# A change to a kernel

A Trainium2 kernel in raw Bass. Each change is traced through the code before it is run; then its result is given, and at the end why.

## The kernel

This version passes the check below. Parts that the changes do not touch are left out, as marked.

~~~python
from contextlib import ExitStack
import concourse.bass as bass
from concourse import mybir
ALU = mybir.AluOpType
ACT = mybir.ActivationFunctionType
F32 = mybir.dt.float32
I32 = mybir.dt.int32
BF16 = mybir.dt.bfloat16
F16 = mybir.dt.float16
AX_X = mybir.AxisListType.X
ds = bass.ds
P = 128
D = 64
T = 8
GE = P * T
W = 40
RING = 3
NP = 125
BLK = 5
CN = NP * BLK
BC = BLK * D
WT = 7
BATCH = 22
DRING = BATCH // 2
PAIRS = BATCH // 2
# ... lines 26 to 43 stand in the diff
    assert count % unroll == 0
    longest = max(lag for lag, _ in stages)
    alone = alone or -(-max(longest, 1) // unroll) * unroll
    def step(c, s):
        for lag, body in stages:
            if not isinstance(c, int) or 0 <= c - lag < count:
                body(c - lag, (s - lag) % unroll)
    for c in range(alone):
        step(c, c % unroll)
    if between:
        between()
    with eng.Fori(alone // unroll, count // unroll) as turn:
# ... lines 56 to 61 stand in the diff
        eng.wait_ge(sem, (g + 1) * each)
def build(nc, x, src, dst, edge_attr, edge_weight, w1, b1, w2, b2, u1, c1, u2, c2, out):
    N = x.shape[0]
    E = src.shape[0]
    NB = N // NP
    CHUNKS = NB // BLK
    FULL = E // GE
    GROUPS = FULL + 1
    OVERLAP = FULL * GE - (E - GE)
    BATCHES = 35
    TILES = BATCHES * BATCH
    HALF = (GROUPS - TILES // T, TILES // T)
    REAL = HALF[1] * T
    NHI = -(-N // P)
# ... lines 76 to 80 left out
    table1 = nc.dram_tensor("table1", (N, D), F32, kind="Internal").ap()
    table2 = nc.dram_tensor("table2", (N, D), F32, kind="Internal").ap()
    with ExitStack() as ctx:
        def sb(name, shape, dt=F32):
            return ctx.enter_context(nc.sbuf_tensor(name, shape, dt))
        def psum(name, shape):
            return ctx.enter_context(nc.psum_tensor(name, shape, F32))
        def sem(name):
            return ctx.enter_context(nc.semaphore(name))
# ... lines 90 to 99 left out
        stages = sb("stages", [P, max(2 * BC, DRING * P // 2)])
# ... lines 101 to 103 left out
        hT = node_cols[0:D + 1, :]
        acc1 = nodes[0:D + 1, N:]
        late = sb("late", [P, N + W])
        acc2 = late[0:D, :]
        t_stage = sb("t_stage", [D + 1, 2, CN])
        early = late[:, 0:6 * GE].rearrange("g (k h e) -> g k h e", k=3, h=2)
        wgt_g = early[:, 0]
        dst_i = early[:, 1].bitcast(I32)
        src_i = early[:, 2].bitcast(I32)
        key_g = sb("key_g", [P, GE])
# ... lines 114 to 117 left out
        above = sb("above", [P, 2])
        bad_all = sb("bad_all", [P, 1])
        fast_f = sb("fast_f", [P, 1])
# ... lines 121 to 129 stand in the diff
        pre = rings[:, 2 * RING * T * D:3 * RING * T * D].rearrange("p (s t f) -> p s t f", s=RING, f=D)
        hid_end = 3 * RING * T * D + RING * T * (D + 1)
        hid = rings[:, 3 * RING * T * D:hid_end].rearrange("p (s t f) -> p s t f", s=RING, f=D + 1)
        rows = sb("rows", [P, RING, T, D])
        sq = rows[0:NP, 0:2, 0:BLK, :].rearrange("p s b f -> p s (b f)")
        row_all = rings[0:NP, 0:NB * D]
        adjacency = [nodes[:, 0:NHI * BATCH * WT].rearrange("p (h c) -> p h c", h=NHI),
                     rings[:, 0:NHI * BATCH * WT].rearrange("p (h c) -> p h c", h=NHI)]
        src_f = [key_g[0:HALF[0], :], rings[0:HALF[1], NB * D:NB * D + GE]]
        assert NB * D + GE <= 3 * RING * T * D
        d_key = rings[0:HALF[1], hid_end:hid_end + GE]
        d_hi = rings[0:HALF[1], hid_end + GE:hid_end + 2 * GE].bitcast(I32)
        assert hid_end + 2 * GE >= NHI * BATCH * WT
        t_base = sb("t_base", [HALF[1], T])
# ... lines 144 to 146 left out
        tile_row = sb("tile_row", [1, TILES], I32)
        tile_tab = sb("tile_tab", [P, 2 + PARTS, TILES])
        def by_turn(ap):
            return ap[:, 0:REAL].rearrange("p (g t) -> p t g", t=T)
        tile_key = tile_tab[:, 0, :]
        tile_lo = tile_tab[:, 1, :]
        tile_w = tile_tab[:, 2:, 0:REAL]
        key_bf = key_g[:, :].bitcast(BF16)
        tile_wb = key_bf[:, 0:REAL]
# ... lines 156 to 163 left out
        hot = sb("hot", [P, RING, T, W])
        key_now = sb("key_now", [P, RING, T])
        ident = sb("ident", [P, P])
        ones = sb("ones", [P, P])
# ... lines 168 to 173 left out
        w2u = sb("w2u", [D + 1, D])
        u1a = sb("u1a", [D + 1, D])
        u1b = sb("u1b", [D, D])
        u2_s = sb("u2_s", [D + 1, D])
        pair = [psum(f"pair{i}", [P, 2, 512]) for i in range(4)]
        def wide(slot):
            return pair[slot][0:D, :, :].rearrange("f b n -> f (b n)")[:, 0:BLK * P].rearrange(
                "f (b n) -> f b n", n=P)
# ... lines 182 to 190 left out
        consts_set = sem("consts_set")
# ... lines 192 to 195 left out
        t_hi_made = sem("t_hi_made")
        t_lo_made = sem("t_lo_made")
        w_split = sem("w_split")
# ... lines 199 to 203 left out
        tile_added = sem("tile_added")
        batch_added = sem("batch_added")
        pair_scaled = sem("pair_scaled")
# ... lines 207 to 213 stand in the diff
        key_kept = sem("key_kept")
        range_made = sem("range_made")
        bad_made = sem("bad_made")
# ... lines 217 to 231 left out
        h_staged = sem("h_staged")
        h_turned = sem("h_turned")
        hT_staged = sem("hT_staged")
# ... lines 235 to 243 stand in the diff
        pre_made = sem("pre_made")
        hid_made = sem("hid_made")
        hot_made = sem("hot_made")
        hot_weighed = sem("hot_weighed")
        acc_added = sem("acc_added")
        turn_made = sem("turn_made")
        group_done = sem("group_done")
        above_made = sem("above_made")
        bad_counted = sem("bad_counted")
        last_made = sem("last_made")
        key_moved = sem("key_moved")
        whot_made = sem("whot_made")
# ... lines 256 to 265 stand in the diff
        h2_staged = sem("h2_staged")
        t2_stored = [sem(f"t2_stored{s}") for s in range(2)]
        a_staged = sem("a_staged")
# ... lines 269 to 271 left out
        def build_banks(r):
            return pair[r % 2][:, :, 0:NHI * WT]
# ... lines 274 to 285 left out
        def gathered_wait(eng, g, slot, before):
            turns = -(-(before - slot) // RING) if before else 0
            if isinstance(g, int):
                eng.wait_ge(gathered[slot], (g // RING + 1 + turns) * 16 * T)
            else:
                eng.wait_ge(gathered[slot], ((g - slot) // RING + 1 + turns) * 16 * T)
# ... lines 292 to 294 left out
        def rest_of_half(eng, body):
            for g in range(RING * BATCHES, HALF[0]):
                body(g, g % RING)
        block = ctx.enter_context(nc.Block())
        @block.sync
        def _(sp):
# ... lines 301 to 304 left out
            def load_groups(tile, dram, loaded):
                sp.dma_start(tile[0:1, 0, :], dram[E - GE:E].rearrange("(o e) -> o e", o=1)).then_inc(loaded, 16)
                split = (HALF[0] - 1) * GE
                sp.dma_start(tile[1:HALF[0], 0, :],
                             dram[0:split].rearrange("(g e) -> g e", e=GE)).then_inc(loaded, 16)
                sp.dma_start(tile[0:HALF[1], 1, :],
                             dram[split:FULL * GE].rearrange("(g e) -> g e", e=GE)).then_inc(loaded, 16)
            load_groups(src_i, src, src_loaded)
# ... lines 313 to 319 stand in the diff
                wait_step(sp, t1_staged, c)
                sp.dma_start(blocks(table1, c), by_block(chunked(row_all, c))).then_inc(t1_stored[slot], 16)
# ... lines 322 to 329 stand in the diff
            steps(sp, CHUNKS, 2, store_t2)
            for s in range(2):
                sp.wait_ge(t2_stored[s], 16 * CHUNKS // 2)
            sp.dma_start(h2, table2[0:(NHI - 1) * P, :].rearrange("(h p) f -> p h f", p=P)).then_inc(h2_loaded, 16)
            sp.dma_start(h2_last[0:NLAST, :], table2[(NHI - 1) * P:N, :]).then_inc(h2_loaded, 16)
            def store_out(c, slot):
                wait_step(sp, out_staged, c)
                sp.dma_start(blocks(out, c), by_block(chunked(x_all, c))).then_inc(out_stored[slot], 16)
# ... lines 338 to 344 left out
        def _(pool):
# ... lines 346 to 358 left out
            for to, of in ((w1b2[0:D, 0:D], w1[D:2 * D, :]),
                           (w1b2[D:P, D:P], w1[D:2 * D, :]), (w2b[0:D, :], w2),
                           (w2b[D:D + 1, :], b2.rearrange("(o f) -> o f", o=1)),
                           (u1a[0:D, :], u1[0:D, :]), (u1b[:, :], u1[D:2 * D, :]), (u2_s[0:D, :], u2),
                           (u1a[D:D + 1, :], c1.rearrange("(o f) -> o f", o=1)),
                           (u2_s[D:D + 1, :], c2.rearrange("(o f) -> o f", o=1))):
                pool.dma_start(to, of).then_inc(par_loaded, 16)
            pool.iota(iota_key[:, :], [[1, NHI * WT]], base=0, channel_multiplier=0,
# ... lines 367 to 408 stand in the diff
                def body(c, slot):
                    wait_step(act, ln_cent, c + (n - 1) * CHUNKS)
                    act.activation(sq[:, slot, :], chunked(cent, c), ACT.Square).then_inc(ln_sq, 1)
                return body
            def root(n):
                def body(c, slot):
                    wait_step(act, ln_var, c + (n - 1) * CHUNKS)
# ... lines 416 to 424 stand in the diff
                wait_step(act, h_turned, c)
                wait_step(act, t1_made, c - 2)
                act.copy(t_stage[0:D, slot, :].rearrange("f (b n) -> f b n", n=NP), wide(slot)[:, :, 0:NP])
                act.copy(hT[0:D, ds(c * CN, CN)].rearrange("f (b n) -> f b n", n=NP),
                         wide(slot)[:, :, 0:NP]).then_inc(hT_staged, 1)
            def stage_t1(c, slot):
                wait_step(act, t1_made, c)
                act.copy(chunked(row_all, c), tall(slot)).then_inc(t1_staged, 1)
            def keep(k, to):
                h = k % 2
                g0, n = h * HALF[0], HALF[h]
                for q in range(2):
                    act.wait_ge(key_turned, 2 * k + q + 1)
                    act.copy(to[:, g0:g0 + n, 4 * q:4 * q + 4].rearrange("p g t -> p t g"),
                             pair[3][:, q, :].rearrange("p (t g) -> p t g", g=P)[:, :, 0:n]).then_inc(key_kept, 1)
            def keep_sources():
# ... lines 441 to 450 stand in the diff
                                pair[3][0:1, 1, h * P:h * P + HALF[h]])
# ... lines 452 to 484 stand in the diff
                    for k in (1, 2):
                        last = act.activation(hot_w[k][:, i % DRING, :], hot_eq[:, i % DRING, :], ACT.Copy,
                                              scale=tile_now[:, b, 2 + k, i:i + 1])
                last.then_inc(pair_scaled, 1)
            def dense_turn(j, b):
                for n in range(PAIRS):
                    r = j * PAIRS + n
                    if not isinstance(j, int) or r + 1 < BATCHES * PAIRS:
                        scale_pair((n + 1) % PAIRS, (b + (n + 1) // PAIRS) % 2, r + 1)
                    if n == 0 and (not isinstance(j, int) or j >= 2):
                        act.wait_ge(applied, j - 1)
# ... lines 496 to 504 stand in the diff
                for s in range(2):
                    act.wait_ge(t1_stored[s], 16 * CHUNKS // 2)
# ... lines 507 to 517 stand in the diff
                act.copy(t_stage[0:D, slot, :], acc2[:, ds(c * CN, CN)]).then_inc(a_staged, 1)
            steps(act, CHUNKS, 2, stage_a)
        @block.tensor
        def _(pe):
# ... lines 522 to 547 stand in the diff
            def turn_h(c, slot):
                wait_step(pe, h_staged, c)
                wait_step(pe, hT_staged, c - 2)
                hold()
                for b in range(BLK):
                    last = pe.transpose(wide(slot)[:, b, 0:NP], h_stage[:, slot, b * D:(b + 1) * D],
                                        ident[0:NP, 0:NP])
                last.then_inc(h_turned, 1)
            def make_t1(c, slot):
# ... lines 557 to 560 left out
                for b in range(BLK):
                    last = pe.matmul(tall(slot)[:, b * D:(b + 1) * D], t_stage[:, slot, b * NP:(b + 1) * NP],
# ... lines 563 to 571 left out
            pe.wait_ge(key_kept, 4)
            pe.wait_ge(bad_made, 3)
            pe.matmul(pair[3][:, 0, 0:3], ones[:, :], bad[:, :], start=True, stop=True).then_inc(bad_summed, 1)
            for h in range(2):
                pe.wait_ge(range_made, 3 * 2 + 1 + h)
                pe.transpose(pair[3][0:1, 1, h * P:h * P + HALF[h]], base[0:HALF[h], h:h + 1],
                             ident[0:HALF[h], 0:HALF[h]]).then_inc(base_turned, 1)
# ... lines 579 to 630 stand in the diff
                    last = pe.matmul(pair[2][0:D, b % 2, 0:BATCH * WT], of, adjacency[b % 2][:, hi, :],
                                     start=(hi == 0), stop=(hi == NHI - 1))
                return last
            def dense_turn(j, b):
                for n in range(PAIRS):
# ... lines 636 to 638 left out
                    for i in (2 * n, 2 * n + 1):
                        for k in range(PARTS):
                            last = pe.matmul(build_banks(b + n)[:, i % 2, :], hot_w[k][:, i % DRING, :],
                                             hot_key[:, i % DRING, :], start=(k == 0), stop=(k == PARTS - 1))
                    last.then_inc(pair_made, 1)
                    if not (isinstance(j, int) and j == 0):
                        if n == 0:
# ... lines 646 to 648 left out
                            else:
                                pe.wait_ge(batch_added, j - 1)
                        last = apply(1 - b, n * NHI // PAIRS, (n + 1) * NHI // PAIRS)
                        if n == PAIRS - 1:
                            last.then_inc(applied, 1)
                    if n in SUM_AFTER:
                        u = SUM_AFTER.index(n)
# ... lines 656 to 667 stand in the diff
                    pe.wait_ge(made, g_made * WINDOWS + k + 1)
                    product().then_inc(wseg_made, 1)
# ... lines 670 to 687 stand in the diff
                wait_step(pe, x1_made, c - 2)
                for b in range(BLK):
                    last = pe.matmul(tall(slot)[:, b * D:(b + 1) * D], t_stage[:, slot, b * NP:(b + 1) * NP],
                                     u2_s[:, :], start=True, stop=True)
                last.then_inc(up_made, 1)
            piped(pe, CHUNKS, 2, ((0, make_g), (1, make_up)))
            pe.wait_ge(x1_made, CHUNKS)
# ... lines 695 to 716 left out
        def _(dve):
            def centre(n):
                def body(c, slot):
                    k = c + (n - 1) * CHUNKS
                    dve.tensor_reduce(of_chunk(row_sum, c), by_block(chunked(x_all, c)), AX_X,
                                      ALU.add).then_inc(ln_sum, 1)
                    wait_step(dve, ln_sum, k)
                    dve.tensor_scalar(of_chunk(mean, c), of_chunk(row_sum, c), 1.0 / D, None,
                                      ALU.mult).then_inc(ln_mean, 1)
                    wait_step(dve, ln_mean, k)
                    dve.tensor_tensor(by_block(chunked(cent, c)), by_block(chunked(x_all, c)),
                                      spread(of_chunk(mean, c), D), ALU.subtract).then_inc(ln_cent, 1)
                return body
            def variance(n):
                def body(c, slot):
                    wait_step(dve, ln_sq, c + (n - 1) * CHUNKS)
                    dve.tensor_reduce(of_chunk(var, c), by_block(sq[:, slot, :]), AX_X, ALU.add).then_inc(ln_var, 1)
                return body
# ... lines 735 to 748 left out
            def keep(k, to):
                h = k % 2
                g0, n = h * HALF[0], HALF[h]
                for q in range(2):
                    dve.wait_ge(key_turned, 2 * k + q + 1)
                    dve.tensor_copy(to[:, g0:g0 + n, 4 * q:4 * q + 4].rearrange("p g t -> p t g"),
                                    pair[3][:, q, :].rearrange("p (t g) -> p t g", g=P)[:, :, 0:n]).then_inc(key_kept, 1)
# ... lines 756 to 801 left out
            for k in range(2, 4):
                n = HALF[k - 2]
                dve.wait_ge(key_turned, 2 * k)
                dve.wait_ge(range_made, 7 + k - 2)
                made = dve.tensor_scalar(key_g[0:n, :], dst_i[0:n, k - 2, :], base[0:n, k - 2:k - 1], None, ALU.subtract)
                if k == 2:
                    made.then_inc(last_made, 1)
                    dve.wait_ge(last_made, 1)
# ... lines 810 to 851 stand in the diff
            def over_window(ap):
# ... lines 853 to 876 stand in the diff
                                  ALU.is_equal).then_inc(hot_made, 1)
                wait_step(dve, hot_made, g + GROUPS)
                dve.tensor_tensor(hot[:, slot, :, :], hot[:, slot, :, :], over_window(at_group(wgt, g)),
                                  ALU.mult).then_inc(hot_weighed, 1)
            def add_group(g, bank):
                start = dve.value_load(base_row[0:1, ds(g, 1)], min_val=0, max_val=N)
                wait_step(dve, group_done, g + GROUPS)
                wait_step(dve, acc_added, g - 1 + GROUPS)
                to = acc2[:, ds(start, W)]
# ... lines 886 to 891 left out
            def add_tile(start, i, bank):
                to = acc2[:, ds(start, WT)]
# ... lines 894 to 959 left out
            def windows(acc, m, g, slot, done, weigh):
                n0 = (g + done) * WINDOWS
                dve.tensor_copy(key_now[:, slot, :], at_group(rel, g)).then_inc(key_moved, 1)
                moved0 = (g + done) * (WINDOWS + 1)
                with dve.Fori(0, WINDOWS) as k:
                    dve.wait_ge(key_moved, moved0 + k + 1)
                    dve.tensor_tensor(hot[:, slot, :, :], iota_bc, over_window(key_now[:, slot, :]),
                                      ALU.is_equal).then_inc(whot_made, 1)
                    dve.wait_ge(whot_made, n0 + k + 1)
                    if weigh:
                        dve.tensor_tensor(hot[:, slot, :, :], hot[:, slot, :, :], over_window(at_group(wgt, g)),
                                          ALU.mult).then_inc(whot_weighed, 1)
# ... lines 972 to 1008 stand in the diff
                dense_turns(dve, dense_turn)
                add_group(RING * BATCHES - 1, (RING * BATCHES - 1) % 2)
                dve.wait_ge(acc_added, RING * BATCHES + GROUPS)
                add_batch(BATCHES - 2)
                rest_of_half(dve, rest)
                dve.wait_ge(acc_added, HALF[0] + GROUPS)
                add_batch(BATCHES - 1)
# ... lines 1016 to 1037 left out
    shape = _np.asarray(inputs['x']).shape
# ... lines 1039 to 1042 left out
~~~

## The check

Each version is built for the chip and then run in the instruction-level simulator with its race detector on. The run must end, and the outputs must be finite and agree with the reference within bounds. A version can fail by a data race, a semaphore race, a deadlock, NaN or inf, wrong values, a read of memory that it has not written, or a refusal by the build. The simulator fills memory that was never written with NaN and refuses most reads of bytes that still belong to an earlier tile.

## Change 1, to the kernel above

~~~diff
--- before.py
+++ after.py
@@ -26,18 +26,14 @@
 SUM_AFTER = (3, 7, 10)
 PARTS = 3
 FAR = -20000.0
-def steps(eng, count, unroll, body, between=None, beside=None, times=0):
+TWO = 2
+FIRST = 3
+ALONE = 18
+def steps(eng, count, unroll, body):
     assert count % unroll == 0
     for slot in range(unroll):
         body(slot, slot)
-    if between:
-        between()
-    if times:
-        with eng.Fori(1, 1 + times) as turn:
-            beside(turn)
-            for slot in range(unroll):
-                body(turn * unroll + slot, slot)
-    with eng.Fori(1 + times, count // unroll) as turn:
+    with eng.Fori(1, count // unroll) as turn:
         for slot in range(unroll):
             body(turn * unroll + slot, slot)
 def piped(eng, count, unroll, stages, between=None, alone=None):
@@ -56,6 +52,22 @@
         for s in range(unroll):
             step(turn * unroll + s, s)
     for c in range(count, count + longest):
+        step(c, c % unroll)
+def in_turns(eng, count, unroll, stages, aside, alone):
+    longest = max(lag for lag, _ in stages)
+    whole = count // unroll
+    assert alone % unroll == 0 and alone >= longest
+    def step(c, s):
+        for lag, body in stages:
+            if not isinstance(c, int) or 0 <= c - lag < count:
+                body(c - lag, (s - lag) % unroll)
+    for c in range(alone):
+        step(c, c % unroll)
+        aside(c)
+    with eng.Fori(alone // unroll, whole) as turn:
+        for s in range(unroll):
+            step(turn * unroll + s, s)
+    for c in range(whole * unroll, count + longest):
         step(c, c % unroll)
 def wait_step(eng, sem, g, each=1):
     if not isinstance(g, int) or g >= 0:
@@ -121,9 +133,8 @@
         fast_i = sb("fast_i", [P, 1], I32)
         base_row = sb("base_row", [1, GROUPS], I32)
         rel = sb("rel", [P, GROUPS, T])
-        idx = sb("idx", [P, GROUPS + RING, T], I32)
+        idx = sb("idx", [P, GROUPS, T], I32)
         wgt = sb("wgt", [P, GROUPS, T])
-        idx_ring = sb("idx_ring", [P, RING, T], I32)
         rings = sb("rings", [P, 3 * RING * T * D + RING * T * (D + 1) + 2 * GE])
         ea_ring = rings[:, 0:RING * T * D].rearrange("p (s f) -> p s f", s=RING)
         eaT = rings[:, RING * T * D:2 * RING * T * D].rearrange("p (s a e) -> p s a e", s=RING, e=P)
@@ -207,7 +218,6 @@
         applied = sem("applied")
         pool_step = sem("pool_step")
         pe_held = sem("pe_held")
-        pool_held = sem("pool_held")
         ones_set = sem("ones_set")
         key_made = sem("key_made")
         key_turned = sem("key_turned")
@@ -235,9 +245,8 @@
         t1_made = sem("t1_made")
         t1_staged = sem("t1_staged")
         t1_stored = [sem(f"t1_stored{s}") for s in range(2)]
-        idx_ready = sem("idx_ready")
         gathered = [sem(f"gathered{s}") for s in range(RING)]
-        ea_loaded = [sem(f"ea_loaded{s}") for s in range(RING)]
+        ea_loaded = [sem(f"ea_loaded{s}") for s in range(TWO)]
         ea_turned = sem("ea_turned")
         eaT_kept = sem("eaT_kept")
         q_made = sem("q_made")
@@ -256,10 +265,7 @@
         whot_weighed = sem("whot_weighed")
         wseg_made = sem("wseg_made")
         wacc_added = sem("wacc_added")
-        part_made = sem("part_made")
-        part_kept = sem("part_kept")
         g_made = sem("g_made")
-        g_summed = sem("g_summed")
         g_staged = sem("g_staged")
         up_made = sem("up_made")
         x1_made = sem("x1_made")
@@ -313,7 +319,7 @@
             load_groups(dst_i, dst, dst_loaded)
             load_groups(wgt_g, edge_weight, wgt_loaded)
             def load_ea(g, slot):
-                wait_step(sp, ea_turned, g - RING)
+                wait_step(sp, ea_turned, g - TWO)
                 rows_of = edge_attr[ds(edge_row(g), GE), :].rearrange("(p t) f -> p (t f)", t=T)
                 sp.dma_start(ea_ring[:, slot, :], rows_of).then_inc(ea_loaded[slot], 16)
             def store_t1(c, slot):
@@ -322,8 +328,7 @@
             steps(sp, CHUNKS, 2, store_t1)
             for s in range(2):
                 sp.wait_ge(t1_stored[s], 16 * CHUNKS // 2)
-            steps(sp, FULL, RING, load_ea)
-            load_ea(FULL, 0)
+            steps(sp, GROUPS, TWO, load_ea)
             def store_t2(c, slot):
                 wait_step(sp, h2_staged, c)
                 sp.dma_start(blocks(table2, c), by_block(chunked(row_all, c))).then_inc(t2_stored[slot], 16)
@@ -367,42 +372,46 @@
                       allow_small_or_imprecise_dtypes=True).then_inc(consts_set, 1)
             pool.memset(h2_last[:, :], 0.0).then_inc(consts_set, 1)
             pool.memset(hid[:, :, :, D:D + 1], 1.0).then_inc(consts_set, 1)
-            pool.memset(idx[:, GROUPS:, :], 0).then_inc(consts_set, 1)
             pool.memset(tile_tab[:, :, REAL:], FAR).then_inc(consts_set, 1)
             pool.memset(tile_row[:, REAL:], 0).then_inc(consts_set, 1)
             pool.wait_ge(src_loaded, 48)
             for k in range(2):
                 pool.tensor_copy(src_f[k], src_i[0:HALF[k], k, :]).then_inc(key_made, 1)
             pool.memset(acc1[:, :], 0.0).then_inc(consts_set, 1)
-            def gather(table, g, slot, used, before, refills):
-                wait_step(pool, idx_ready, g + refills)
-                wait_step(pool, used, g - RING + before)
-                pool.sem_inc(pool_held, 1)
+            def gather(table, g, slot):
                 for t in range(T):
                     pool.indirect_dma_start(
                         out=rows[:, slot, t, :], out_offset=None, in_=table,
-                        in_offset=bass.IndirectOffsetOnAxis(ap=idx_ring[:, slot, t:t + 1], axis=0),
+                        in_offset=bass.IndirectOffsetOnAxis(ap=idx[:, g, t:t + 1], axis=0),
                     ).then_inc(gathered[slot], 16)
+            def gather1(g):
+                if g >= RING:
+                    pool.wait_ge(pre_made, g - RING + 1)
+                gather(table1, g, g % RING)
+            def gather2(g):
+                if g >= RING:
+                    pool.wait_ge(group_done, GROUPS + g - RING + 1)
+                gather(table2, g, g % RING)
             pool.wait_ge(key_made, 2)
-            pool.wait_ge(consts_set, 13)
+            pool.wait_ge(consts_set, 12)
             pool.memset(hT[D:D + 1, :], 1.0).then_inc(ones_set, 1)
+            pool.wait_ge(key_kept, 4)
             for s in range(2):
                 pool.wait_ge(t1_stored[s], 16 * CHUNKS // 2)
-            steps(pool, FULL, RING, lambda g, slot: gather(table1, g, slot, pre_made, 0, 0))
-            gather(table1, FULL, 0, pre_made, 0, 0)
+            for g in range(GROUPS):
+                gather1(g)
             pool.wait_ge(pre_made, GROUPS)
             for s in range(2):
                 pool.wait_ge(t2_stored[s], 16 * CHUNKS // 2)
-            def gather2(g, slot):
-                gather(table2, g, slot, group_done, GROUPS, GROUPS + RING)
+            for g in range(HALF[0]):
+                gather2(g)
             pool.wait_ge(fast_made, 2)
             fast = pool.value_load(fast_i[0:1, 0:1], min_val=0, max_val=1)
             with pool.If(fast > 0):
-                steps(pool, HALF[0] - 1, RING, gather2)
-                gather2(HALF[0] - 1, 0)
+                pool.nop()
             with pool.Else():
-                steps(pool, FULL, RING, gather2)
-                gather2(FULL, 0)
+                for g in range(HALF[0], GROUPS):
+                    gather2(g)
         @block.scalar
         def _(act):
             def square(n):
@@ -416,9 +425,6 @@
                     act.activation(of_chunk(std, c), of_chunk(var, c), ACT.Sqrt, bias=eps[0:NP, :],
                                    scale=1.0 / D).then_inc(ln_std, 1)
                 return body
-            def refill_idx(g, slot):
-                act.copy(idx_ring[:, slot, :], idx[:, ds(g, 1), :].rearrange("p o t -> p (o t)")
-                         if not isinstance(g, int) else idx[:, g, :]).then_inc(idx_ready, 1)
             act.wait_ge(consts_set, 1)
             act.activation(fast_f[0:NP, :], eps[0:NP, :], ACT.Sqrt)
             def stage_hT(c, slot):
@@ -441,10 +447,8 @@
                 for k in range(2):
                     keep(k, idx)
             piped(act, CHUNKS, 2, ((1, root(1)), (0, square(1)), (2, stage_hT), (3, stage_t1)), keep_sources, 8)
-            act.wait_ge(consts_set, 13)
+            act.wait_ge(consts_set, 12)
             act.wait_ge(key_kept, 4)
-            for s in range(RING):
-                refill_idx(s, s)
             act.wait_ge(base_turned, 2)
             for h in range(2):
                 last = act.copy(base_row[:, h * HALF[0]:h * HALF[0] + HALF[h]],
@@ -452,33 +456,26 @@
             last.then_inc(base_made, 1)
             for k in range(2, 4):
                 keep(k, rel)
-            def pass1(g, slot):
+            def keep_eaT(g, slot):
                 wait_step(act, ea_turned, g)
-                wait_step(act, q_made, g - RING)
+                wait_step(act, q_made, g - TWO)
                 act.copy(eaT[:, slot, :, :].rearrange("p a e -> p (a e)"), pair[slot][:, 0, :]).then_inc(eaT_kept, 1)
+            def make_hid(g, slot):
                 wait_step(act, pre_made, g)
-                wait_step(act, group_done, g - RING)
+                wait_step(act, group_done, g - TWO)
                 act.activation(hid[:, slot, :, 0:D], pre[:, slot, :, :], ACT.Relu).then_inc(hid_made, 1)
-                refill_idx(g + RING, slot)
-            def clear_sums():
-                act.wait_ge(key_kept, 20)
-                act.activation(acc2, ones[0:D, 0:1].to_broadcast([D, N + W]), ACT.Copy,
-                               scale=0.0).then_inc(batch_added, 1)
-                act.sem_inc(part_kept, 1)
-            def keep_part(turn):
-                act.wait_ge(part_made, turn)
-                act.copy(hT[0:D, ds((turn - 1) * NP, NP)], pair[3][0:D, 1, 0:NP]).then_inc(part_kept, 1)
-            steps(act, FULL, RING, pass1, clear_sums, keep_part, NB)
-            pass1(FULL, 0)
+            def clear_sums(c):
+                if c == ALONE - 1:
+                    act.wait_ge(key_kept, 20)
+                    act.activation(acc2, ones[0:D, 0:1].to_broadcast([D, N + W]), ACT.Copy,
+                                   scale=0.0).then_inc(batch_added, 1)
+            in_turns(act, GROUPS, TWO, ((2, make_hid), (0, keep_eaT)), clear_sums, ALONE)
             def stage_g(c, slot):
-                wait_step(act, g_summed, c)
-                act.activation(t_stage[0:D, slot, :], t_stage[0:D, slot, :], ACT.Relu).then_inc(g_staged, 1)
+                wait_step(act, g_made, c)
+                wait_step(act, up_made, c - 2)
+                act.activation(t_stage[0:D, slot, :].rearrange("f (b n) -> f b n", n=NP),
+                               wide(slot)[:, :, 0:NP], ACT.Relu).then_inc(g_staged, 1)
             piped(act, CHUNKS, 2, ((0, stage_g), (2, root(2)), (1, square(2))))
-            for s in range(RING):
-                refill_idx(s, s)
-            def pass2(g, slot):
-                wait_step(act, group_done, g + GROUPS)
-                refill_idx(g + RING, slot)
             def scale_pair(n, b, r):
                 act.wait_ge(pair_hot, r + 1)
                 for i in (2 * n, 2 * n + 1):
@@ -496,9 +493,6 @@
                     act.wait_ge(pair_made, r + 1)
                     act.copy(adjacency[b][:, :, n * 2 * WT:(n + 1) * 2 * WT].rearrange("p h (t w) -> p t h w", t=2),
                              build_banks(b + n).rearrange("p t (h w) -> p t h w", w=WT)).then_inc(pair_kept, 1)
-                    if n % 4 == 1 and (n > 1 or not isinstance(j, int) or j):
-                        u = n // 4
-                        pass2(j * RING + u - 1, (u - 1) % RING)
             act.wait_ge(fast_made, 2)
             fast = act.value_load(fast_i[0:1, 0:1], min_val=0, max_val=1)
             with act.If(fast > 0):
@@ -507,11 +501,8 @@
                     act.wait_ge(t2_stored[s], 16 * CHUNKS // 2)
                 scale_pair(0, 0, 0)
                 dense_turns(act, dense_turn)
-                pass2(RING * BATCHES - 1, RING - 1)
-                rest_of_half(act, pass2)
             with act.Else():
-                steps(act, FULL, RING, pass2)
-                pass2(FULL, 0)
+                act.nop()
             act.wait_ge(turn_made, 2)
             def stage_a(c, slot):
                 wait_step(act, a_turned, c - 2)
@@ -522,26 +513,28 @@
             def hold():
                 pe.sem_inc(pe_held, 1)
             pe.wait_ge(consts_set, 6)
-            def turn(k):
+            def turn_half(k, q, bank):
                 h = k % 2 if k < 6 else 1
                 n = HALF[h]
                 if k in (4, 5):
                     pe.wait_ge(wgt_loaded, 48)
                 if k not in (4, 5, 8, 9):
                     pe.wait_ge(key_made, k + 1 if k < 4 else k - 1)
+                for t in range(4 * q, 4 * q + 4):
+                    if k < 6:
+                        of = src_f[k] if k < 2 else key_g[0:n, :] if k < 4 else wgt_g[0:n, h, :]
+                        of = of.rearrange("g (p t) -> g t p", t=T)[:, t, :]
+                    elif k < 9:
+                        of = (d_key, key_g[0:n, :], wgt_g[0:n, 1, :])[k - 6][:, t * P:(t + 1) * P]
+                    else:
+                        of = t_base[:, t:t + 1]
+                    last = pe.transpose(pair[3][0:of.shape[1], bank, (t % 4) * P:(t % 4) * P + n], of, ident[0:n, 0:n])
+                last.then_inc(key_turned, 1)
+            def turn(k):
                 for q in range(2):
                     if 2 * k + q >= 2:
                         pe.wait_ge(key_kept, 2 * k + q - 1)
-                    for t in range(4 * q, 4 * q + 4):
-                        if k < 6:
-                            of = src_f[k] if k < 2 else key_g[0:n, :] if k < 4 else wgt_g[0:n, h, :]
-                            of = of.rearrange("g (p t) -> g t p", t=T)[:, t, :]
-                        elif k < 9:
-                            of = (d_key, key_g[0:n, :], wgt_g[0:n, 1, :])[k - 6][:, t * P:(t + 1) * P]
-                        else:
-                            of = t_base[:, t:t + 1]
-                        last = pe.transpose(pair[3][0:of.shape[1], q, (t % 4) * P:(t % 4) * P + n], of, ident[0:n, 0:n])
-                    last.then_inc(key_turned, 1)
+                    turn_half(k, q, q)
             def turn_sources():
                 for k in range(2):
                     turn(k)
@@ -579,52 +572,45 @@
             pe.wait_ge(base_made, 1)
             for k in range(2, 4):
                 turn(k)
-            def make_part(turn):
-                pe.wait_ge(part_kept, turn)
-                hold()
-                pe.matmul(pair[3][0:D, 1, 0:NP], u1a[:, :], hT[:, ds((turn - 1) * NP, NP)],
-                          start=True, stop=True).then_inc(part_made, 1)
             pe.wait_ge(ones_set, 1)
-            def turn_rest():
-                for k in range(4, 10):
-                    turn(k)
-                pe.wait_ge(key_kept, 20)
-            def turn_rest_fast():
-                pe.wait_ge(acc_added, RING)
-                turn_rest()
+            def turn_aside(c):
+                i = c - FIRST
+                if 0 <= i < 12:
+                    pe.wait_ge(key_kept, 8 + i)
+                    turn_half(4 + i // 2, i % 2, 1)
             pe.wait_ge(key_kept, 8)
-            pe.wait_ge(consts_set, 13)
+            pe.wait_ge(consts_set, 12)
             pe.wait_ge(fast_made, 2)
             fast = pe.value_load(fast_i[0:1, 0:1], min_val=0, max_val=1)
-            def products(g, slot):
-                pe.wait_ge(ea_loaded[slot], g // RING * 16 + 16) if isinstance(g, int) else \
-                    pe.wait_ge(ea_loaded[slot], (g - slot) // RING * 16 + 16)
-                wait_step(pe, eaT_kept, g - RING)
+            def turn_ea(g, slot):
+                pe.wait_ge(ea_loaded[slot], g // TWO * 16 + 16) if isinstance(g, int) else \
+                    pe.wait_ge(ea_loaded[slot], (g - slot) // TWO * 16 + 16)
+                wait_step(pe, eaT_kept, g - TWO)
                 for a in range(T // 2):
                     last = pe.transpose(pair[slot][:, 0, a * P:(a + 1) * P],
                                         ea_ring[:, slot, a * P:(a + 1) * P], ident[:, :])
                 last.then_inc(ea_turned, 1)
+            def make_q(g, slot):
                 wait_step(pe, eaT_kept, g)
-                wait_step(pe, pre_made, g - RING)
+                wait_step(pe, pre_made, g - TWO)
                 for a in range(T // 2):
                     last = pe.matmul(pair[slot][:, 1, a * P:(a + 1) * P], eaT[:, slot, a, :], w1b2[:, :],
                                      start=True, stop=True)
                 last.then_inc(q_made, 1)
-            def segment(lhs, slot, bank, m):
+            def segment(out, lhs, slot, m):
                 for t in range(T):
-                    last = pe.matmul(pair[3][0:m, bank, 0:W], lhs[:, slot, t, 0:m], hot[:, slot, t, :],
+                    last = pe.matmul(out[0:m, 0:W], lhs[:, slot, t, 0:m], hot[:, slot, t, :],
                                      start=(t == 0), stop=(t == T - 1))
                 return last
-            def fast1(g, slot):
-                products(g, slot)
+            def sum_hid(g, slot):
                 wait_step(pe, hot_made, g)
                 wait_step(pe, hid_made, g)
-                wait_step(pe, acc_added, g - 1)
-                segment(hid, slot, 0, D + 1).then_inc(group_done, 1)
+                wait_step(pe, acc_added, g - TWO)
+                segment(pair[2][:, slot, :], hid, slot, D + 1).then_inc(group_done, 1)
             def segment2(g, slot, bank):
                 wait_step(pe, hot_weighed, g)
                 gathered_wait(pe, g, slot, GROUPS)
-                segment(rows, slot, bank, D).then_inc(group_done, 1)
+                segment(pair[3][:, bank, :], rows, slot, D).then_inc(group_done, 1)
             def apply(b, low, high):
                 for hi in range(low, high):
                     of = h2_last[:, :] if hi == NHI - 1 else h2[:, hi, :]
@@ -656,12 +642,11 @@
                         wait_step(pe, acc_added, j * RING + u - 2 + GROUPS)
                         segment2(j * RING + u, u, (b * RING + u) % 2)
             def slow1(g, slot):
-                products(g, slot)
                 wait_step(pe, hid_made, g)
-                windows(lambda: segment(hid, slot, 0, D + 1), whot_made, g, g)
+                windows(lambda: segment(pair[3][:, 0, :], hid, slot, D + 1), whot_made, g, g)
             def slow2(g, slot):
                 gathered_wait(pe, g, slot, GROUPS)
-                windows(lambda: segment(rows, slot, 0, D), whot_weighed, g, g + GROUPS)
+                windows(lambda: segment(pair[3][:, 0, :], rows, slot, D), whot_weighed, g, g + GROUPS)
             def windows(product, made, g_made, g_done):
                 hold()
                 with pe.Fori(0, WINDOWS) as k:
@@ -670,18 +655,17 @@
                     pe.wait_ge(wacc_added, g_done * WINDOWS + k + 1)
                 pe.nop().then_inc(group_done, 1)
             with pe.If(fast > 0):
-                steps(pe, FULL, RING, fast1, turn_rest_fast, make_part, NB)
-                fast1(FULL, 0)
+                in_turns(pe, GROUPS, TWO, ((3, sum_hid), (0, turn_ea), (1, make_q)), turn_aside, ALONE)
             with pe.Else():
-                steps(pe, FULL, RING, slow1, turn_rest, make_part, NB)
-                slow1(FULL, 0)
+                in_turns(pe, GROUPS, TWO, ((3, slow1), (0, turn_ea), (1, make_q)), turn_aside, ALONE)
             pe.wait_ge(turn_made, 1)
             def make_g(c, slot):
-                wait_step(pe, g_summed, c - 2)
+                wait_step(pe, g_staged, c - 2)
                 for b0, nb in ((0, 4), (4, 1)):
-                    last = pe.matmul(wide(slot)[:, b0:b0 + nb, 0:NP], w2u[:, :],
-                                     acc1[:, ds(c * CN + b0 * NP, nb * NP)].rearrange("f (b n) -> f b n", n=NP),
-                                     start=True, stop=True)
+                    for w, of in ((u1a, hT), (w2u, acc1)):
+                        last = pe.matmul(wide(slot)[:, b0:b0 + nb, 0:NP], w[:, :],
+                                         of[:, ds(c * CN + b0 * NP, nb * NP)].rearrange("f (b n) -> f b n", n=NP),
+                                         start=(w is u1a), stop=(w is w2u))
                 last.then_inc(g_made, 1)
             def make_up(c, slot):
                 wait_step(pe, g_staged, c)
@@ -810,42 +794,50 @@
                     dve.memset(key_g[0:1, 0:OVERLAP], FAR).then_inc(key_made, 1)
                 else:
                     made.then_inc(key_made, 1)
-            def rest_of_tables():
-                for k in range(4, 6):
-                    keep(k, wgt)
+            def keep_weights(i):
+                h, q = i // 2, i % 2
+                g0, n = h * HALF[0], HALF[h]
+                dve.wait_ge(key_turned, 8 + i + 1)
+                dve.tensor_copy(wgt[:, g0:g0 + n, 4 * q:4 * q + 4].rearrange("p g t -> p t g"),
+                                pair[3][:, 1, :].rearrange("p (t g) -> p t g", g=P)[:, :, 0:n]).then_inc(key_kept, 1)
+            def keep_tiles(i, to):
+                q = i % 2
+                dve.wait_ge(key_turned, 8 + i + 1)
+                dve.tensor_copy(to[:, 4 * q:4 * q + 4, :],
+                                pair[3][0:to.shape[0], 1, :].rearrange("p (t g) -> p t g", g=P)[:, :, 0:HALF[1]]
+                                ).then_inc(key_kept, 1)
+            def keep_aside(c):
                 n = HALF[1]
-                dve.tensor_scalar(d_hi, src_i[0:n, 1, :], 7, None, ALU.arith_shift_right).then_inc(t_hi_made, 1)
-                dve.wait_ge(t_hi_made, 1)
-                dve.scalar_tensor_tensor(out=d_key, in0=d_hi, scalar=float(WT), in1=d_key, op0=ALU.mult,
-                                         op1=ALU.add).then_inc(key_made, 1)
-                dve.wait_ge(key_made, 5)
-                dve.tensor_scalar(d_hi, src_i[0:n, 1, :], P - 1, None, ALU.bitwise_and).then_inc(t_lo_made, 1)
-                dve.wait_ge(t_lo_made, 1)
-                dve.wait_ge(key_turned, 8)
-                dve.tensor_copy(key_g[0:n, :], d_hi).then_inc(key_made, 1)
-                def keep_tiles(k, to):
-                    for q in range(2):
-                        dve.wait_ge(key_turned, 2 * k + q + 1)
-                        dve.tensor_copy(to[:, 4 * q:4 * q + 4, :],
-                                        pair[3][0:to.shape[0], q, :].rearrange("p (t g) -> p t g", g=P)[:, :, 0:n]
-                                        ).then_inc(key_kept, 1)
-                keep_tiles(6, by_turn(tile_key))
-                keep_tiles(7, by_turn(tile_lo))
-                keep_tiles(8, by_turn(tile_w[:, 0, :]))
-                keep_tiles(9, by_turn(tile_row[:, :]))
-                dve.wait_ge(key_kept, 18)
-                for k in range(PARTS - 1):
-                    if k:
-                        dve.wait_ge(w_split, 3 * k)
-                    dve.tensor_copy(tile_wb, tile_w[:, k, :]).then_inc(w_split, 1)
-                    dve.wait_ge(w_split, 3 * k + 1)
-                    dve.tensor_tensor(tile_w[:, k + 1, :], tile_w[:, k, :], tile_wb,
-                                      ALU.subtract).then_inc(w_split, 1)
-                    dve.wait_ge(w_split, 3 * k + 2)
-                    dve.tensor_copy(tile_w[:, k, :], tile_wb).then_inc(w_split, 1)
+                if c == FIRST - 1:
+                    dve.tensor_scalar(d_hi, src_i[0:n, 1, :], 7, None, ALU.arith_shift_right).then_inc(t_hi_made, 1)
+                    dve.wait_ge(t_hi_made, 1)
+                    dve.scalar_tensor_tensor(out=d_key, in0=d_hi, scalar=float(WT), in1=d_key, op0=ALU.mult,
+                                             op1=ALU.add).then_inc(key_made, 1)
+                if c == FIRST:
+                    dve.wait_ge(key_made, 5)
+                    dve.tensor_scalar(d_hi, src_i[0:n, 1, :], P - 1, None, ALU.bitwise_and).then_inc(t_lo_made, 1)
+                    dve.wait_ge(t_lo_made, 1)
+                    dve.wait_ge(key_turned, 8)
+                    dve.tensor_copy(key_g[0:n, :], d_hi).then_inc(key_made, 1)
+                i = c - FIRST - 1
+                if 0 <= i < 4:
+                    keep_weights(i)
+                elif 4 <= i < 12:
+                    keep_tiles(i, by_turn((tile_key, tile_lo, tile_w[:, 0, :], tile_row[:, :])[i // 2 - 2]))
+                if i == 12:
+                    dve.wait_ge(key_kept, 18)
+                    for k in range(PARTS - 1):
+                        if k:
+                            dve.wait_ge(w_split, 3 * k)
+                        dve.tensor_copy(tile_wb, tile_w[:, k, :]).then_inc(w_split, 1)
+                        dve.wait_ge(w_split, 3 * k + 1)
+                        dve.tensor_tensor(tile_w[:, k + 1, :], tile_w[:, k, :], tile_wb,
+                                          ALU.subtract).then_inc(w_split, 1)
+                        dve.wait_ge(w_split, 3 * k + 2)
+                        dve.tensor_copy(tile_w[:, k, :], tile_wb).then_inc(w_split, 1)
             dve.wait_ge(base_made, 1)
             dve.wait_ge(fast_made, 2)
-            dve.wait_ge(consts_set, 13)
+            dve.wait_ge(consts_set, 12)
             dve.wait_ge(key_kept, 8)
             fast = dve.value_load(fast_i[0:1, 0:1], min_val=0, max_val=1)
             iota_bc = iota[:, :].rearrange("p (o w) -> p o w", o=1).to_broadcast([P, T, W])
@@ -853,24 +845,26 @@
                 return ap.rearrange("p (t o) -> p t o", o=1).to_broadcast([P, T, W])
             def at_group(table, g):
                 return table[:, g, :] if isinstance(g, int) else table[:, ds(g, 1), :].rearrange("p o t -> p (o t)")
-            def add_product(g, slot):
-                gathered_wait(dve, g, slot, 0)
+            def add_product(g, place):
+                slot = place % TWO
+                gathered_wait(dve, g, place % RING, 0)
                 wait_step(dve, q_made, g)
-                wait_step(dve, hid_made, g - RING)
-                dve.tensor_tensor(pre[:, slot, :, :], rows[:, slot, :, :],
+                wait_step(dve, hid_made, g - TWO)
+                dve.tensor_tensor(pre[:, slot, :, :], rows[:, place % RING, :, :],
                                   pair[slot][:, 1, :].rearrange("p (t f) -> p t f", f=D), ALU.add).then_inc(pre_made, 1)
-            def accumulate(acc, m, start, n, done):
+            def accumulate(acc, m, start, of, done):
                 to = acc[:, ds(start, W)]
-                dve.tensor_tensor(to, to, pair[3][0:m, 0, 0:W], ALU.add).then_inc(done, 1)
-            def fast1(g, slot):
-                wait_step(dve, group_done, g - RING)
+                dve.tensor_tensor(to, to, of[0:m, 0:W], ALU.add).then_inc(done, 1)
+            def make_hot(g, place):
+                slot = place % TWO
+                wait_step(dve, group_done, g - TWO)
                 dve.tensor_tensor(hot[:, slot, :, :], iota_bc, over_window(at_group(rel, g)),
                                   ALU.is_equal).then_inc(hot_made, 1)
+            def add_sums(g, place):
                 start = dve.value_load(base_row[0:1, ds(g, 1)], min_val=0, max_val=N)
-                add_product(g, slot)
                 wait_step(dve, group_done, g)
                 wait_step(dve, acc_added, g - 1)
-                accumulate(acc1, D + 1, start, g, acc_added)
+                accumulate(acc1, D + 1, start, pair[2][:, place % TWO, :], acc_added)
             def group_hot(g, slot):
                 wait_step(dve, group_done, g - RING + GROUPS)
                 dve.tensor_tensor(hot[:, slot, :, :], iota_bc, over_window(at_group(rel, g)),
@@ -972,37 +966,28 @@
                     dve.tensor_scalar(key_now[:, slot, :], key_now[:, slot, :], -float(W), None,
                                       ALU.add).then_inc(key_moved, 1)
                     dve.wait_ge(wseg_made, n0 + k + 1)
-                    accumulate(acc, m, k * W, None, wacc_added)
+                    accumulate(acc, m, k * W, pair[3][:, 0, :], wacc_added)
                     dve.wait_ge(wacc_added, n0 + k + 1)
-            def slow1(g, slot):
-                add_product(g, slot)
-                windows(acc1, D + 1, g, slot, 0, False)
+            def slow1(g, place):
+                add_product(g, place)
+                windows(acc1, D + 1, g, place % TWO, 0, False)
                 dve.wait_ge(group_done, g + 1)
             def slow2(g, slot):
                 windows(acc2, D, g, slot, GROUPS, True)
                 dve.wait_ge(group_done, g + 1 + GROUPS)
             with dve.If(fast > 0):
-                steps(dve, FULL, RING, fast1, rest_of_tables)
-                fast1(FULL, 0)
+                in_turns(dve, GROUPS, TWO * RING, ((3, make_hot), (3, add_product), (4, add_sums)), keep_aside, ALONE)
                 dve.wait_ge(acc_added, GROUPS)
             with dve.Else():
-                steps(dve, FULL, RING, slow1, rest_of_tables)
-                slow1(FULL, 0)
+                in_turns(dve, GROUPS, TWO * RING, ((3, slow1),), keep_aside, ALONE)
             dve.nop().then_inc(turn_made, 1)
-            def sum_g(c, slot):
-                wait_step(dve, g_made, c)
-                wait_step(dve, up_made, c - 2)
-                dve.tensor_tensor(t_stage[0:D, slot, :].rearrange("f (b n) -> f b n", n=NP),
-                                  hT[0:D, ds(c * CN, CN)].rearrange("f (b n) -> f b n", n=NP),
-                                  wide(slot)[:, :, 0:NP], ALU.add).then_inc(g_summed, 1)
-            dve.wait_ge(part_kept, 1 + NB)
             def add_up(c, slot):
                 wait_step(dve, up_made, c)
                 dve.tensor_tensor(chunked(x_all, c), chunked(x_all, c), tall(slot), ALU.add).then_inc(x1_made, 1)
                 wait_step(dve, x1_made, c)
             def stage_h2(c, slot):
                 normalise(2, c, chunked(row_all, c), h2_staged)
-            piped(dve, CHUNKS, 2, ((0, sum_g), (2, variance(2)), (1, add_up), (1, centre(2)), (2, stage_h2)), alone=4)
+            piped(dve, CHUNKS, 2, ((2, variance(2)), (1, add_up), (1, centre(2)), (2, stage_h2)), alone=4)
             dve.wait_ge(batch_added, 1)
             with dve.If(fast > 0):
                 stage_columns(0, 0)
~~~

### Trace

1. The diff, hunk by hunk.
 - Helpers: `steps` loses its asides, `in_turns` is new, and `TWO=2, FIRST=3, ALONE=18`.
 - SBUF: `idx` loses RING groups and `idx_ring` goes.
 - Semaphores: `pool_held, idx_ready, part_made, part_kept, g_summed` go; `ea_loaded` has two.
 - SP: `load_ea` on two slots.
 - Pool: one memset fewer, gathers unrolled and reading `idx` directly.
 - ACT: `pass1` is split into `keep_eaT` and `make_hid`; refills and `pass2` go; `stage_g` reads PSUM.
 - PE: `turn_half`, staged `turn_ea/make_q/sum_hid`, sums in `pair[2]`, side transposes in `pair[3]` bank 1, `make_g` accumulates two products.
 - DVE: `keep_aside`, `make_hot/add_product/add_sums`, `sum_g` gone.

2. Sizes. The old code steps FULL and `HALF[0] - 1` by 3, HALF[1] = 770//8 = 96, and RING*BATCHES = 105 groups lie in the first half. The smallest fit is HALF[0]=106, FULL=201, GROUPS=202. Is `steps(sp, GROUPS, TWO, ...)` refused by its assert? 202 is even, so not there; E is not printed, and an odd GROUPS would be refused. SBUF shrinks by 192 bytes per partition.

3. Constants. `consts_set` falls from 13 to 12 with the removed `idx[:, GROUPS:, :]` memset. All three users changed to 12, and Pool's own wait also reads 12. The PE wait for 6 concerns increments before the removed one: seven stood in the printed Pool tail, so six precede it. It closes.

4. `in_turns`. For TWO: c=0..17 are alone, `Fori(9, 101)` covers 18..201, then the tail runs to 201+longest. For DVE, unroll 6: 18 alone, `Fori(3, 33)` covers 18..197, and `range(198, 206)` finishes. The tail filters with `0 <= c - lag < count`. In the loop c-lag is at least 14. `(s - lag) % unroll` gives place; place%2 and place%3 equal g%2 and g%3, since 6 divides into both. `gathered_wait` at s=0, lag 3 has g=6*turn-3, slot 0: (6*turn-3)//3 + 1 is exact.

5. Slot reuse in pass 1, two slots each.
 - `ea_ring`: SP waits `ea_turned, g - TWO`.
 - `pair[slot]` bank 0: `turn_ea` waits `eaT_kept, g - TWO`.
 - `eaT`: ACT waits `q_made, g - TWO`.
 - `pair[slot]` bank 1: `make_q` waits `pre_made, g - TWO`.
 - `pre`: DVE waits `hid_made, g - TWO`.
 - `hid`: ACT waits `group_done, g - TWO`.
 - `hot`: DVE waits the same.
 - `pair[2][:, slot]`: `sum_hid` waits `acc_added, g - TWO`, and DVE reads after `group_done, g`.
 Every pair of users is ordered. The Trainium skill's page on PSUM says two engines on one bank and quadrant collide; here concurrent users sit on different banks.

6. Does the staging deadlock? At step c:
 - PE does sum_hid(c-3), turn_ea(c), make_q(c-1).
 - ACT does make_hid(c-2), keep_eaT(c).
 - DVE does hot(c-3), product(c-3), sums(c-4).
 PE c needs ACT c-1 (hid c-3, eaT c-1) and DVE c (hot c-3, pre c-3). DVE c needs PE c-1 (sum c-4), PE c-2 (q c-3) and ACT c-3. ACT c needs DVE c+1 (pre c-2) for make_hid, then PE c for ea_turned. DVE c+1's product comes before its sums and needs q(c-2) from PE c-1. PE c needs only ACT c-1, never ACT c. The chain descends. At the start, PE 0 does turn_ea(0), ACT 0 keeps it, PE 1 makes q(0), ACT 1 keeps eaT(1), PE 2 makes q(1), and DVE 3 makes pre(0), freeing ACT 2. PE 3 needs hid(0) from ACT 2. It runs.

7. The asides. PE at c=3+i waits `key_kept, 8 + i`; DVE keeps i-1 at c=3+i after its step c, which needs PE no further than c-1. DVE's keep i at c=4+i waits `key_turned, 9 + i`, made by PE aside c-1. For i=4 (k=6) `key_made` 5 comes at DVE c=2; for i=6 (k=7) `key_made` 6 comes at c=3 after `key_turned, 8`, already met. The last keep, i=11, is at c=15 and makes `key_kept` 20; ACT's clear at c=17 waits 20. i=12 at c=16 splits the weights, having waited 18, past the key_g transposes it overwrites.

8. Bank 1 of `pair[3]`: the next transpose waits for the previous read, and the earlier base-row copy precedes `base_made`. Shapes: keep_tiles reads `pair[3][0:to.shape[0], 1]`, one partition for `tile_row`, matching `t_base[:, t:t+1]`. `d_key` and `d_hi` lie past `hid_end`, clear of the rings. wgt_g is read by the k=8 transposes before `key_kept` 18, so acc2's clear at 20 is safe.

9. Gathers. `idx[:, g, t:t+1]` is written by ACT `keep(k, idx)` in four parts; Pool waits `key_kept, 4`. Rows reuse: gather1(3) waits `pre_made` 1, and DVE has then read rows slot 0. gather2(3) waits `group_done` 203, group 0 of pass 2. The `gathered` totals are unchanged: 68, 67, 67 turns. A later group's gather on a semaphore is issued only after its predecessor was waited on, and each wait takes the total of a group's eight DMAs (`16 * T`), so no wait can pass on the mixing of two DMAs that the skill's DMA page warns of. First gathers also need sq, which aliases rows, to be finished: t1 stored follows normalisation; pass 2 waits `t2_stored`.
 Is `pool_held` needed? It is an increment with no printed waiter; the waits still stand ahead of the DMAs in Pool's queue. Its purpose is not printed.
 Fast: 106 gathers, then a nop. Slow: the other 96. PE uses HALF[0] groups in the fast branch.

10. Removed `pass2` on ACT: its only products were idx refills. Rings as adjacency are still guarded by `t2_stored`, and `stage_a` by `turn_made, 2`.

11. `make_g`. For (0,4): u1a·hT start, then w2u·acc1 stop, 500 columns in bank 0. Then (4,1) in bank 1. Each group closes before the other opens, and they lie in different banks, so `first_mm` clearing does no harm. Contraction is 65 on both; hT row 64 is ones under `ones_set`, carrying c1. hT rows 0..63 are no longer overwritten by parts, so the sum is the same u1a·hT + w2u·acc1. acc1 is finished under `turn_made, 1`, after `acc_added, GROUPS`.
 `stage_g` waits `g_made` and `up_made, c - 2`, protecting `t_stage`; `make_g` waits `g_staged, c - 2`, protecting `wide`. ACT may read PSUM and write SBUF. DVE's chain starts at lag 1: add_up(c-1) needs make_up(c-1), which needs g_staged(c-1). variance(c-2) needs square(c-2) from ACT step c-1; stage_h2(c-2) needs root(c-2), which ACT does before square(c-1). No cycle.

12. Slow branch: DVE step c makes pre(c-3), then runs windows until `group_done`; PE step c waits hid(c-3) from ACT c-1, which needs only that pre. The asides follow the step on both sides. Bank 0 of `pair[3]` is separate from bank 1. `segment` and `accumulate` callers printed have the new arguments.

13. Weighing. No fault was found. The riskiest new accesses are the side transposes in `pair[3]` bank 1 during the pass, closed by `pe.wait_ge(key_kept, 8 + i)`, and `pair[2]`, closed by `wait_step(pe, acc_added, g - TWO)`. What remains is the unprinted lines (`tall`, `edge_row`, the parity of GROUPS). The forecast is a pass.

Verdict before the run: it passes the check (chance of passing: 80 in 100).

### Result

The version passed the check. It also gave the right result on a Trainium2 chip.

## Why change 1 passed

A near version failed with a data race:

~~~text
PsumBankConflict: PSUM bank conflict (core 0): PE WRITE(pair3) and the earlier DVE READ(pair3) both use PSUM bank 6, partitions 0-31, and nothing orders them: the earlier instruction is DVE instruction #95 and engine PE is only synchronized with DVE instructions through #94.
Prior Instruction I-14509 : DVE TensorTensor out=[dt.float32@nodes_set:R[DVE_tmp_14514][[12540, 65], [1, 40]]] in=[dt.float32@nodes_set:R[DVE_tmp_14514][[12540, 65], [1, 40]], dt.float32@pair3_set:[[1024, 65], [1, 40]]] op=AluOpType.add  update:S[acc_added]++1
[cut]
~~~

From that version to this one (the hunks that bear on the fault; 8 others are left out):

~~~diff
--- before.py
+++ after.py
@@ -27,5 +27,5 @@
 PARTS = 3
 FAR = -20000.0
-SUM_COLS = 64
+TWO = 2
 FIRST = 3
 ALONE = 18
@@ -585,7 +584,7 @@
             fast = pe.value_load(fast_i[0:1, 0:1], min_val=0, max_val=1)
             def turn_ea(g, slot):
-                pe.wait_ge(ea_loaded[slot], g // RING * 16 + 16) if isinstance(g, int) else \
-                    pe.wait_ge(ea_loaded[slot], (g - slot) // RING * 16 + 16)
-                wait_step(pe, eaT_kept, g - RING)
+                pe.wait_ge(ea_loaded[slot], g // TWO * 16 + 16) if isinstance(g, int) else \
+                    pe.wait_ge(ea_loaded[slot], (g - slot) // TWO * 16 + 16)
+                wait_step(pe, eaT_kept, g - TWO)
                 for a in range(T // 2):
                     last = pe.transpose(pair[slot][:, 0, a * P:(a + 1) * P],
@@ -594,12 +593,12 @@
             def make_q(g, slot):
                 wait_step(pe, eaT_kept, g)
-                wait_step(pe, pre_made, g - RING)
+                wait_step(pe, pre_made, g - TWO)
                 for a in range(T // 2):
                     last = pe.matmul(pair[slot][:, 1, a * P:(a + 1) * P], eaT[:, slot, a, :], w1b2[:, :],
                                      start=True, stop=True)
                 last.then_inc(q_made, 1)
-            def segment(lhs, slot, bank, m, col=0):
+            def segment(out, lhs, slot, m):
                 for t in range(T):
-                    last = pe.matmul(pair[3][0:m, bank, col:col + W], lhs[:, slot, t, 0:m], hot[:, slot, t, :],
+                    last = pe.matmul(out[0:m, 0:W], lhs[:, slot, t, 0:m], hot[:, slot, t, :],
                                      start=(t == 0), stop=(t == T - 1))
                 return last
@@ -607,10 +606,10 @@
                 wait_step(pe, hot_made, g)
                 wait_step(pe, hid_made, g)
-                wait_step(pe, acc_added, g - RING)
-                segment(hid, slot, 0, D + 1, slot * SUM_COLS).then_inc(group_done, 1)
+                wait_step(pe, acc_added, g - TWO)
+                segment(pair[2][:, slot, :], hid, slot, D + 1).then_inc(group_done, 1)
             def segment2(g, slot, bank):
                 wait_step(pe, hot_weighed, g)
                 gathered_wait(pe, g, slot, GROUPS)
-                segment(rows, slot, bank, D).then_inc(group_done, 1)
+                segment(pair[3][:, bank, :], rows, slot, D).then_inc(group_done, 1)
             def apply(b, low, high):
                 for hi in range(low, high):
@@ -657,7 +656,7 @@
                 pe.nop().then_inc(group_done, 1)
             with pe.If(fast > 0):
-                in_turns(pe, GROUPS, RING, ((3, sum_hid), (0, turn_ea), (1, make_q)), turn_aside, ALONE)
+                in_turns(pe, GROUPS, TWO, ((3, sum_hid), (0, turn_ea), (1, make_q)), turn_aside, ALONE)
             with pe.Else():
-                in_turns(pe, GROUPS, RING, ((3, slow1), (0, turn_ea), (1, make_q)), turn_aside, ALONE)
+                in_turns(pe, GROUPS, TWO, ((3, slow1), (0, turn_ea), (1, make_q)), turn_aside, ALONE)
             pe.wait_ge(turn_made, 1)
             def make_g(c, slot):
@@ -847,22 +846,24 @@
             def at_group(table, g):
                 return table[:, g, :] if isinstance(g, int) else table[:, ds(g, 1), :].rearrange("p o t -> p (o t)")
-            def add_product(g, slot):
-                gathered_wait(dve, g, slot, 0)
+            def add_product(g, place):
+                slot = place % TWO
+                gathered_wait(dve, g, place % RING, 0)
                 wait_step(dve, q_made, g)
-                wait_step(dve, hid_made, g - RING)
-                dve.tensor_tensor(pre[:, slot, :, :], rows[:, slot, :, :],
+                wait_step(dve, hid_made, g - TWO)
+                dve.tensor_tensor(pre[:, slot, :, :], rows[:, place % RING, :, :],
                                   pair[slot][:, 1, :].rearrange("p (t f) -> p t f", f=D), ALU.add).then_inc(pre_made, 1)
-            def accumulate(acc, m, start, done, col=0):
+            def accumulate(acc, m, start, of, done):
                 to = acc[:, ds(start, W)]
-                dve.tensor_tensor(to, to, pair[3][0:m, 0, col:col + W], ALU.add).then_inc(done, 1)
-            def make_hot(g, slot):
-                wait_step(dve, group_done, g - RING)
+                dve.tensor_tensor(to, to, of[0:m, 0:W], ALU.add).then_inc(done, 1)
+            def make_hot(g, place):
+                slot = place % TWO
+                wait_step(dve, group_done, g - TWO)
                 dve.tensor_tensor(hot[:, slot, :, :], iota_bc, over_window(at_group(rel, g)),
                                   ALU.is_equal).then_inc(hot_made, 1)
-            def add_sums(g, slot):
+            def add_sums(g, place):
                 start = dve.value_load(base_row[0:1, ds(g, 1)], min_val=0, max_val=N)
                 wait_step(dve, group_done, g)
                 wait_step(dve, acc_added, g - 1)
-                accumulate(acc1, D + 1, start, acc_added, slot * SUM_COLS)
+                accumulate(acc1, D + 1, start, pair[2][:, place % TWO, :], acc_added)
             def group_hot(g, slot):
                 wait_step(dve, group_done, g - RING + GROUPS)
~~~

The easiest place to break is the staggered sum: PE starts group g's `segment` while DVE may still be adding an earlier group. The Trainium skill's PSUM page gives the rule: two engines may not access one bank and quadrant together, even at disjoint columns.

The near version kept the sums of three slots in bank 0 of `pair[3]`, separated only by `slot * SUM_COLS`, and waited `wait_step(pe, acc_added, g - RING)`. That wait frees the same columns but covers neither of DVE's additions of groups g-2 and g-1. In the stage order printed in change 1, DVE adds group g-2 before `make_hot` of group g, whose `hot_made` PE also waits for, so the addition of group g-1 is the one left unordered with the write. The message shows this: a PE write to pair3, bank 6, against a DVE add into `nodes` that increments `acc_added`, with PE synchronized one DVE instruction short. The PE instruction is not named; likely it is `sum_hid` of a following group.

Here `segment(pair[2][:, slot, :], hid, slot, D + 1)` gives each of two slots its own bank, and `wait_step(pe, acc_added, g - TWO)` ensures group g-2, the last reader of that bank, has been added. Group g-1 sits in the other bank. Cutting the ring to `TWO` frees `pair[2]`: `turn_ea` and `make_q` use `pair[slot]`, which with three slots included it. Bank 1 of `pair[3]` carries the side transposes, ordered by `pe.wait_ge(key_kept, 8 + i)`.

The trace in hindsight. The forecast was right. Step 5 decided it: it tied `pair[2][:, slot]` to `acc_added, g - TWO` and put concurrent users on different banks.

Step 12 is false in "which needs only that pre": ACT's `make_hid` of group c-3 also waits `group_done, g - TWO`, that is group c-5, and follows ACT step c-2. PE reached both by its step c-2, so no cycle follows.

Step 2's 202 groups are a smallest fit, since E is not printed; the pass shows that the even-count assert held for the built shape. Step 3's six earlier increments rest on left-out lines, and the pass settles that the counts of 6 and 12 are met. Step 13's doubt over `tall` and `edge_row` is settled for the branch the run took. The printed result does not name that branch.

To carry over. When partial sums of successive groups are overlapped between PE and DVE, check that every bank PE writes was last read by a group its wait covers; separate columns of one bank are not enough.
